# A change to a kernel

A Trainium2 kernel in raw Bass. Each change is traced through the code before it is run; then its result is given, and at the end why.

## The inputs

From the reference program:

~~~python
kernel_name = 'mk_flamingo_gated_d2_seqx_r4_58bd3a'
~~~

The reference program's inputs, by name, type and shape:

~~~text
x: float32 [8, 100, 512]
ctx_2048: float32 [8, 361, 512]
g_xattn: float32 [2]
g_ffn: float32 [2]
L0_xattn_wq: float32 [512, 2048]
L0_xattn_wk: float32 [512, 512]
L0_xattn_wv: float32 [512, 512]
L0_xattn_wo: float32 [2048, 512]
L0_xattn_wk_ctx: float32 [512, 512]
L0_xattn_wv_ctx: float32 [512, 512]
L0_xattn_q_norm_w: float32 [128]
L0_xattn_k_norm_w: float32 [128]
L0_ffn_w_fc: float32 [1280, 512]
L0_ffn_w_proj: float32 [512, 1280]
L1_xattn_Wq: float32 [512, 512]
L1_xattn_bq: float32 [512]
L1_xattn_Wkv: float32 [512, 1024]
L1_xattn_bkv: float32 [1024]
L1_xattn_Wp: float32 [512, 512]
L1_xattn_bp: float32 [512]
L1_ffn_gate_w: float32 [16, 512]
L1_ffn_w1: float32 [16, 512, 352]
L1_ffn_w2: float32 [16, 352, 512]
L1_ffn_sw1: float32 [1, 512, 352]
L1_ffn_sw2: float32 [1, 352, 512]
~~~

## The kernel

This version passes the check below. Parts that the changes do not touch are left out, as marked.

~~~python
from contextlib import ExitStack
import concourse.bass as bass
from concourse import mybir
F32 = mybir.dt.float32
BF16 = mybir.dt.bfloat16
ALU = mybir.AluOpType
ACT = mybir.ActivationFunctionType
AX = mybir.AxisListType.X
NB, T, D = 8, 100, 512
SC = 361
KC = D // 128
CROWS = (128, 128, 105)
NC = len(CROWS)
COFF = (0, 128, 256)
HQ, HKV, HD = 16, 4, 128
# ... lines 16 to 21 left out
FH = 1280
FC = FH // 128
HALF = NB // 2
H1, D1 = 16, 32
# ... lines 26 to 37 left out
def layer0_attention(nc, env, x, ctxT, wq, wk, wv, wo, wkc, wvc, qw, kw, cos, sin, gates):
    X, ident, gate = env["X"], env["ident"], env["gate"]
    with ExitStack() as ctx:
        def sb(name, shape, dt=F32):
            return ctx.enter_context(nc.sbuf_tensor("a_" + name, shape, dt))
        def ps(name, shape, dt=F32):
            return ctx.enter_context(nc.psum_tensor("a_" + name, shape, dt))
        def sem(name):
            return ctx.enter_context(nc.semaphore("a_" + name))
        wq_sb = sb("wq", [128, KC, HQ * HD])
# ... lines 48 to 51 left out
        xn, xnT = sb("xn", [T, D]), sb("xnT", [128, KC, T])
# ... lines 53 to 70 left out
        identb, mask = sb("identb", [T, T], BF16), sb("mask", [T, T], BF16)
        mx, nm = sb("mx", [T, HQ]), sb("nm", [T, HQ])
        den, rden = sb("den", [T, HQ]), sb("rden", [T, HQ])
# ... lines 74 to 78 left out
        pT = [ps(f"pT{i}", [128, 512]) for i in range(2)]
# ... lines 80 to 93 left out
        s_full, nm_ready = sem("s_full"), sem("nm_ready")
# ... lines 95 to 105 left out
        def _(sp):
            sp.dma_start(X[0:T], x.rearrange("b p d -> p b d")).then_inc(x_in, 16)
# ... lines 108 to 128 left out
        def _(pe):
            def piece(u, j, first=False):
# ... lines 131 to 149 left out
                if j <= KS or j == VS:
                    pe.wait_ge(piece_dve, DVEP * u + XT + 1)
                    n, lhs = T, [xnT[:, c, :] for c in range(KC)]
                else:
                    k = j - (K0 if j < VS else V0)
                    pe.wait_ge(ctx_in, 16 * (u + 1))
                    n, lhs = CROWS[k], [ctx_sb[:, c, COFF[k]:COFF[k] + CROWS[k]] for c in range(KC)]
# ... lines 157 to 186 left out
            def scores(b, h):
# ... lines 188 to 191 left out
                nc.tensor.matmul(pS[h % 2][0:T, SC:KEYS0], identb[:], mask[:], start=False, stop=True)\
                    .then_inc(s_full, 1)
# ... lines 194 to 210 left out
            def project_out(b, g):
                pe.wait_ge(av_done, 1 + HKV * b + g + 1)
                if g == 0:
                    pe.wait_ge(wo_in, 16)
                    pe.wait_ge(y_done, b + 1)
                for h in range(REP * g, REP * g + REP):
                    mm = nc.tensor.matmul(pY[0:T, :], aT[:, h, :], wo_sb[:, h, :], start=(h == 0), stop=(h == HQ - 1))
                if g == HKV - 1:
                    mm.then_inc(y_full, 1)
# ... lines 220 to 232 left out
            pe.sem_inc(pv_full, 2)
# ... lines 234 to 241 left out
        def _(act):
# ... lines 243 to 249 left out
            def batch(b, more):
                for g in range(HKV):
                    act.wait_ge(turn_full, TURNS * b + g + 1)
                    nc.scalar.copy(qT[:, REP * g:REP * (g + 1), :],
                                   pT[g % 2][:, 0:REP * T].rearrange("p (r t) -> p r t", r=REP)).then_inc(turn_free, 1)
                act.wait_ge(piece_dve, DVEP * b + DVEP)
                nc.scalar.activation(qsr[:], qss[:], ACT.Sqrt, bias=eps_rms[0:T, :])
                nc.scalar.activation(ksr[:], kss[:], ACT.Sqrt, bias=eps_rms[:, :]).then_inc(sqrt_done, 1)
                for j in range(VS, VS + 4):
# ... lines 259 to 261 left out
                    nc.scalar.copy(v_sb[0:n, c, :], pR[j % 2][0:n, :]).then_inc(piece_act, 1)
                for g in range(HKV):
                    act.wait_ge(turn_full, TURNS * b + 4 + g + 1)
                    nc.scalar.copy(kT[:, g, :], pT[g % 2][:, 0:KEYS0]).then_inc(turn_free, 1)
                for i in range(HQ + 2):
                    if i < HQ:
                        act.wait_ge(nm_ready, HQ * b + i + 1)
                        nc.scalar.activation(P[:, i % 3, :], pS[i % 2][0:T, 0:KEYS0], ACT.Exp, bias=nm[:, i:i + 1],
                                             scale=qscale[:, i:i + 1], accum_out=den[:, i:i + 1]).then_inc(exp_done, 1)
                    if more and SLOT.get(i, XT) != XT:
                        squares(b + 1, SLOT[i])
                    if i >= 2:
# ... lines 274 to 277 left out
                        nc.scalar.copy(PTs[:, h // REP % 2, :, h % REP * T:(h % REP + 1) * T],
                                       pT[h % 2][:, 0:4 * T].rearrange("p (c t) -> p c t", c=4)).then_inc(turn_free, 1)
            act.sem_inc(turn_free, 2)
            act.sem_inc(exp_done, 2)
# ... lines 282 to 284 left out
            nc.scalar.activation(std[:], mv[:, :, 1:2], ACT.Sqrt, bias=eps_ln[0:T, :]).then_inc(std_ready, 1)
# ... lines 286 to 291 left out
        def _(dve):
# ... lines 293 to 295 left out
            def rotate(dst, j, c_ap, s_ap):
# ... lines 297 to 305 left out
                nc.vector.tensor_tensor(dst, t1[:], t2[:], ALU.add).then_inc(piece_dve, 1)
# ... lines 307 to 329 left out
            def batch(b, more):
# ... lines 331 to 346 left out
                for i in range(HQ + 5):
                    if i < HQ:
                        dve.wait_ge(s_full, HQ * b + i + 1)
# ... lines 350 to 372 left out
                nc.vector.scalar_tensor_tensor(X[0:T, b, :], pY[0:T, :], gate[0:T, 0:1], X[0:T, b, :],
                                               ALU.mult, ALU.add).then_inc(y_done, 1)
            dve.sem_inc(av_done, 1)
            dve.sem_inc(y_done, 1)
# ... lines 377 to 383 left out
            dve.sem_inc(gate_ready, 1)
# ... lines 385 to 395 left out
            dve.sem_inc(var_ready, 1)
# ... lines 397 to 406 left out
def layer0_ffn(nc, env, w_fcT, w_projT):
    X, ident, gate = env["X"], env["ident"], env["gate"]
    N = HALF * T
    with ExitStack() as ctx:
        def sb(name, shape, dt=F32):
            return ctx.enter_context(nc.sbuf_tensor("b_" + name, shape, dt))
        def ps(name, shape, dt=F32):
            return ctx.enter_context(nc.psum_tensor("b_" + name, shape, dt))
        def sem(name):
            return ctx.enter_context(nc.semaphore("b_" + name))
        wf, wp = sb("wf", [128, KC * FH]), sb("wp", [128, FC * D])
# ... lines 418 to 421 left out
        mean, thr, nthr, scale = sb("mean", [128, 2]), sb("thr", [128, 2]), sb("nthr", [128, 2]), sb("scale", [128, 1])
# ... lines 423 to 435 left out
        q_ready = sem("q_ready")
# ... lines 437 to 451 left out
        def _(pe):
# ... lines 453 to 463 left out
            pe.wait_ge(q_ready, 1)
            pe.wait_ge(xlo_ready, NB)
            with pe.Fori(0, 2) as f:
# ... lines 467 to 475 left out
                pe.wait_ge(q_ready, 2)
# ... lines 477 to 487 left out
        def _(act):
            act.sem_inc(relu_ready, 2)
            act.wait_ge(var_ready, 1)
            nc.scalar.activation(std[:], mv[:, :, 1:2], ACT.Sqrt, bias=eps[:]).then_inc(std_ready, 1)
# ... lines 492 to 509 left out
            with act.Fori(0, 2) as f:
                for m in range(FC + 2):
# ... lines 512 to 515 left out
                    if 1 <= m <= FC:
                        act.wait_ge(sq_ready, 2 + FC * f + m)
                        nc.scalar.copy(hp[:, 0, m - 1, :], hid[:, (m - 1) % 2, :]).then_inc(hi_ready, 1)
                    if m >= 2:
                        act.wait_ge(rest_ready, 2 + FC * f + m - 1)
                        nc.scalar.copy(hp[:, 1, m - 2, :], rest[:, (m - 2) % 2, :]).then_inc(mid_ready, 1)
        @block.vector
        def _(dve):
            dve.sem_inc(o_done, 2)
# ... lines 525 to 531 left out
            dve.sem_inc(var_ready, 1)
# ... lines 533 to 569 left out
            for i, (w, q) in enumerate(((wf, qf), (wp, qp))):
# ... lines 571 to 573 left out
                nc.vector.scalar_tensor_tensor(q[:].rearrange("p c n -> p (c n)"), w[:], thr[:, i:i + 1], below[:],
                                               ALU.is_gt, ALU.subtract).then_inc(q_ready, 1)
                dve.drain()
            dve.sem_inc(sq_ready, 2)
            dve.sem_inc(rest_ready, 2)
            dve.sem_inc(lo_ready, 2)
            with dve.Fori(0, 2) as f:
# ... lines 581 to 597 left out
                for j in range(HALF):
                    dve.wait_ge(o_full, HALF * f + j + 1)
                    nc.vector.scalar_tensor_tensor(X[0:T, HALF * f + j, :], pO[j % 2][0:T, :], scale[0:T, :],
                                                   X[0:T, HALF * f + j, :], ALU.mult, ALU.add).then_inc(o_done, 1)
# ... lines 602 to 609 left out
def layer1_context(nc, env, ctxT, Wkv, bkv):
    X, mv, rstd = env["X"], env["mv"], env["rstd"]
    K3T, V, vstep = env["K3T"], env["V"], env["vstep"]
    NCH = NB * NC
    with ExitStack() as ctx:
        def sb(name, shape, dt=F32):
            return ctx.enter_context(nc.sbuf_tensor("c_" + name, shape, dt))
        def ps(name, shape, dt=F32):
            return ctx.enter_context(nc.psum_tensor("c_" + name, shape, dt))
        def sem(name):
            return ctx.enter_context(nc.semaphore("c_" + name))
# ... lines 621 to 624 left out
        Vf = sb("Vf", [128, NCH, D])
        bias = sb("bias", [128, 2 * D])
        kb, kq, rest = sb("kb", [128, D]), sb("kq", [128, D]), sb("rest", [128, D])
        absv = sb("absv", [128, D])
        amax, step, inv = sb("amax", [128, H1]), sb("step", [128, H1]), sb("inv", [128, H1])
        k3 = sb("k3", [128, 2, H1, 3 * D1], BF16)
        vmax, vall, vinv = sb("vmax", [128, D]), sb("vall", [128, D]), sb("vinv", [128, D])
        stats, std, eps = sb("stats", [T, 6]), sb("std", [T, NB, 1]), sb("eps", [T, 1])
        identb = env["identb"]
        pK = [ps(f"pK{i}", [128, 512]) for i in range(2)]
        pV = [ps(f"pV{i}", [128, 512]) for i in range(2)]
        pT = [[ps(f"pT{i}{j}", [128, 512]) for j in range(2)] for i in range(2)]
# ... lines 637 to 650 left out
        def _(sp):
# ... lines 652 to 654 left out
            sp.dma_start(bias[:], bkv.partition_broadcast(128)).then_inc(bias_in, 16)
            with sp.Fori(1, NB // 2) as w:
# ... lines 657 to 660 left out
        def _(pool):
            nc.gpsimd.memset(identb[:], 0.0)
            pool.drain()
            nc.gpsimd.affine_select(out=identb[:], in_=identb[:], compare_op=ALU.not_equal, fill=1.0, base=0,
# ... lines 665 to 668 left out
        def _(pe):
            def turn(w, k):
# ... lines 671 to 673 left out
                for j in range(2):
                    out = pT[k % 2][j][:].bitcast(BF16)
                    for r in range(8):
                        mm = nc.tensor.transpose(out[0:96, r * 128:r * 128 + n], k3[0:n, k % 2, 8 * j + r, :],
                                                 identb[0:n, 0:n])
                mm.then_inc(turned, 1)
            pe.sem_inc(turned, 2)
            pe.wait_ge(w_in, 16)
            pe.wait_ge(ident_ready, 1)
            with pe.Fori(0, NB // 2) as w:
                for k in range(BODY):
# ... lines 685 to 689 left out
                    for half, out in ((0, pK[k % 2]), (1, pV[k % 2])):
                        for d in range(KC):
                            mm = nc.tensor.matmul(out[0:n, :], ctx_sb[i][:, d, COFF[c]:COFF[c] + n],
                                                  wkv[:, d, half * D:(half + 1) * D], start=(d == 0), stop=(d == KC - 1))
# ... lines 694 to 698 left out
        def _(act):
            act.sem_inc(copied, 4)
            act.wait_ge(var_ready, 1)
            nc.scalar.activation(std[:], mv[:, :, 1:2], ACT.Sqrt, bias=eps[:]).then_inc(std_ready, 1)
            with act.Fori(0, NB // 2) as w:
                for k in range(BODY + 1):
                    if k < BODY:
# ... lines 706 to 708 left out
                        nc.scalar.copy(k3[0:n, k % 2, :, 0:D1], kq[0:n, :].rearrange("p (h d) -> p h d", d=D1))\
# ... lines 710 to 714 left out
                        nc.scalar.copy(k3[0:n, k % 2, :, D1:2 * D1], rest[0:n, :].rearrange("p (h d) -> p h d", d=D1))\
                            .then_inc(mid_ready, 1)
                    if k >= 1:
# ... lines 718 to 721 left out
                        for j in range(2):
                            nc.scalar.copy(K3T[:, 8 * j:8 * j + 8, bass.ds(at, n)],
                                           pT[q % 2][j][:].bitcast(BF16).rearrange("p (r t) -> p r t", t=128)[0:96, :, 0:n])\
                                .then_inc(copied, 1)
        @block.vector
        def _(dve):
            dve.sem_inc(kv_read, 2)
            dve.sem_inc(lo_ready, 1)
# ... lines 730 to 733 left out
            for b in range(NB):
                nc.vector.bn_stats(stats[:], X[0:T, b, :])
# ... lines 736 to 738 left out
            dve.sem_inc(var_ready, 1)
            dve.wait_ge(std_ready, 1)
            nc.vector.reciprocal(rstd[:], std[:])
            with dve.Fori(0, NB // 2) as w:
                for k in range(BODY):
                    i, c = k // NC, k % NC
                    n = CROWS[c]
                    heads = lambda t: t[0:n, :].rearrange("p (h d) -> p h d", d=D1)
                    wide = lambda t: t[0:n, :].unsqueeze(2).to_broadcast([n, H1, D1])
                    dve.wait_ge(kv_full, BODY * w + k + 1)
                    nc.vector.tensor_tensor(kb[0:n, :], pK[k % 2][0:n, :], bias[0:n, 0:D], ALU.add)
                    dve.drain()
                    nc.vector.tensor_reduce(amax[0:n, :], heads(kb), AX, ALU.max, apply_absolute_value=True)
                    dve.drain()
                    fake_quant_steps(nc, dve, amax[0:n, :], step[0:n, :], inv[0:n, :])
                    nc.vector.tensor_tensor(heads(kb), heads(kb), wide(inv), ALU.mult)
                    dve.drain()
                    nc.vector.tensor_scalar(kb[0:n, :], kb[0:n, :], MAGIC, -MAGIC, ALU.add, ALU.add)
                    dve.drain()
                    nc.vector.tensor_tensor(heads(kq), heads(kb), wide(step), ALU.mult).then_inc(kq_ready, 1)
                    ch = 2 * NC * w + NC * i + c
                    nc.vector.tensor_tensor(Vf[0:n, ch, :], pV[k % 2][0:n, :], bias[0:n, D:2 * D], ALU.add)\
                        .then_inc(kv_read, 1)
                    dve.drain()
                    dve.wait_ge(hi_ready, BODY * w + k + 1)
                    nc.vector.tensor_tensor(heads(rest), heads(kq), k3[0:n, k % 2, :, 0:D1], ALU.subtract)\
                        .then_inc(rest_ready, 1)
                    dve.wait_ge(abs_ready, BODY * w + k + 1)
                    nc.vector.tensor_tensor(vmax[0:n, :], absv[0:n, :], vmax[0:n, :], ALU.max)
                    dve.drain()
                    dve.wait_ge(mid_ready, BODY * w + k + 1)
                    nc.vector.tensor_tensor(k3[0:n, k % 2, :, 2 * D1:3 * D1], heads(rest), k3[0:n, k % 2, :, D1:2 * D1],
                                            ALU.subtract).then_inc(lo_ready, 1)
            dve.drain()
            dve.sem_inc(vmax_ready, 1)
            dve.wait_ge(vall_ready, 1)
            fake_quant_steps(nc, dve, vall[:], vstep[:], vinv[:])
            with dve.Fori(0, NB) as b:
                for c in range(NC):
                    n = CROWS[c]
                    v = Vf[0:n, NC * b + c, :]
                    nc.vector.tensor_tensor(v, v, vinv[0:n, :], ALU.mult)
                    dve.drain()
                    nc.vector.tensor_scalar(V[0:n, NC * b + c, :], v, MAGIC, -MAGIC, ALU.add, ALU.add)
def layer1_attention(nc, env, Wq, bq, Wp, bp):
    X, gate, ident, identb, mv, rstd = (env[k] for k in ("X", "gate", "ident", "identb", "mv", "rstd"))
    K3T, V, vstep = env["K3T"], env["V"], env["vstep"]
    PARTS = 3
    PW = -(-KEYS1 // PARTS)
    PIECE = [(s * PW, min(KEYS1, (s + 1) * PW) - s * PW) for s in range(PARTS)]
# ... lines 789 to 794 stand in the diff
        def ps(name, shape, dt=F32):
            return ctx.enter_context(nc.psum_tensor("d_" + name, shape, dt))
        def sem(name):
            return ctx.enter_context(nc.semaphore("d_" + name))
        wq, wp = sb("wq", [128, KC, D]), sb("wp", [128, KC, D])
        bq_sb, bp_sb = sb("bq", [T, D]), sb("bp", [T, D])
        xn, xnT = sb("xn", [T, D]), sb("xnT", [128, KC, T])
        qb = sb("qb", [T, D])
        amax, qinv = sb("amax", [T, H1]), sb("qinv", [T, H1])
# ... lines 804 to 821 stand in the diff
        rounded = sem("rounded")
        t_full = [sem("t0_full"), sem("t1_full")]
        t_free = [sem("t0_free"), sem("t1_free")]
# ... lines 825 to 851 stand in the diff
            return bank
        @block.sync
        def _(sp):
            sp.dma_start(wq[:], Wq.rearrange("(c p) n -> p c n", p=128)).then_inc(w_in, 16)
            sp.dma_start(bq_sb[:], bq.partition_broadcast(T)).then_inc(bias_in, 16)
            sp.dma_start(bp_sb[:], bp.partition_broadcast(T)).then_inc(bias_in, 16)
            sp.dma_start(wp[:], Wp.rearrange("(c p) n -> p c n", p=128)).then_inc(w_in, 16)
        @block.tensor
        def _(pe):
            def take(at, base, name):
                bank, k = at[name]
                pe.wait_ge(t_free[bank], base + k + 1)
                return bank
            def turn_x(at, base, t):
                bank = take(at, base, "x")
                pe.wait_ge(xn_ready, t + 1)
# ... lines 868 to 891 stand in the diff
                    n = min(512, keys - a)
                    mm = nc.tensor.matmul(pS[s][0:T, a:a + n], Q3T[:, h, :], K3T[:, h, key + a:key + a + n],
                                          start=True, stop=True)
                mm.then_inc(s_full[s], 1)
            def turn_probs(at, base, t, h, g):
                if g == 0:
                    pe.wait_ge(rounded, 2 + H1 * t + h + 1)
                bank = take(at, base, ("t", h, g))
                out = pT[bank][:].bitcast(BF16)
                for r in range(G):
                    ch = G * g + r
                    key = SC * (ch // NC) + COFF[ch % NC]
                    mm = nc.tensor.transpose(out[:, r * T:(r + 1) * T], I[:, h % 2, key:key + 128], identb[0:T, 0:T])
                mm.then_inc(t_full[bank], 1)
            def values(at, base, t, h):
                bank, k = at[("t", h, 2)]
                pe.wait_ge(t_free[bank], 1 + base + k + 1)
                bank = take(at, base, ("v", h))
                for ch in range(NCH):
                    n = CROWS[ch % NC]
                    mm = nc.tensor.matmul(pT[bank][0:T, 0:D1], IT[0:n, h % 2, ch, :], V[0:n, ch, h * D1:(h + 1) * D1],
                                          start=(ch == 0), stop=(ch == NCH - 1))
                mm.then_inc(t_full[bank], 1)
            def slot(at, base, t, h, new=None):
                for g in range(PARTS):
                    if new:
# ... lines 918 to 958 stand in the diff
                bank = full(act, at, base, "x")
# ... lines 960 to 981 stand in the diff
            def copy_probs(at, base, t, h):
                for g in range(3):
# ... lines 984 to 1035 stand in the diff
                fake_quant_steps(nc, dve, amax[:], qnew[:], qinv[:], SCALE)
                nc.vector.tensor_tensor(heads(qb), heads(qb), qinv[:].unsqueeze(2).to_broadcast([T, H1, D1]), ALU.mult)
                dve.drain()
                nc.vector.tensor_scalar(q3[:], heads(qb).unsqueeze(2).to_broadcast([T, H1, 3, D1]), MAGIC, -MAGIC,
                                        ALU.add, ALU.add).then_inc(q3_ready, 1)
            def steps(t):
                nc.vector.tensor_copy(qstep[:], qnew[:])
                nc.vector.tensor_scalar(nqstep[:], qnew[:], -1.0, None, ALU.mult)
                dve.drain()
            def maxima(t, h):
                first = PARTS * (h % 2)
                for s, (_, keys) in enumerate(PIECE):
                    dve.wait_ge(s_full[s], H1 * t + h + 1)
# ... lines 1049 to 1056 stand in the diff
                nc.vector.tensor_scalar(I[:, h % 2, 0:KEYS1], E[:, h % 2, :], MAGIC, -MAGIC, ALU.add, ALU.add)\
                    .then_inc(rounded, 1)
            def finish(t):
                nc.vector.tensor_reduce(rden[:], dsum[:], AX, ALU.add)
# ... lines 1061 to 1095 stand in the diff
                nc.vector.memset(I[:, i, KEYS1:KEYS1 + PAD], 0.0)
            dve.wait_ge(bias_in, 32)
# ... lines 1098 to 1112 stand in the diff
    GR, GS = 4, 4
    with ExitStack() as ctx:
        def sb(name, shape, dt=F32):
            return ctx.enter_context(nc.sbuf_tensor("e_" + name, shape, dt))
        def ps(name, shape, dt=F32):
            return ctx.enter_context(nc.psum_tensor("e_" + name, shape, dt))
        def sem(name):
            return ctx.enter_context(nc.semaphore("e_" + name))
        NW = 2
        w1_sb = [sb(f"w1{i}", [128, KC, EH]) for i in range(NW)]
        w2_sb = [sb(f"w2{i}", [128, len(EROWS), D]) for i in range(NW)]
        gw = sb("gw", [128, KC, NE])
        xn = sb("xn", [T, 2, D])
        xT = sb("xT", [128, KC, NB * T])
        hT = sb("hT", [128, 2, len(EROWS), N])
        stats, mv, eps = sb("stats", [T, 6]), sb("mv", [T, NB, 2]), sb("eps", [T, 1])
        std, rstd = sb("std", [T, NB, 1]), sb("rstd", [T, NB, 1])
        score = sb("score", [T, NB, NE])
        pair = sb("pair", [T, NB * GR, 6])
        gscore = sb("gscore", [T, NB, GR])
        grank, gcmp = sb("grank", [T, NB, GR]), sb("gcmp", [T, NB, GR])
        rank, cmp = sb("rank", [T, NB, NE]), sb("cmp", [T, NB, NE])
        total = sb("total", [T, NB, 1])
        weight = sb("weight", [T, NB, NE + 1])
        pH = [ps(f"pH{i}", [128, 512]) for i in range(3)]
        pO = [ps(f"pO{i}", [128, 512]) for i in range(4)]
# ... lines 1139 to 1152 left out
        def number(e, i):
            return e if isinstance(e, int) else NW * e + i
        @block.sync
        def _(sp):
# ... lines 1157 to 1163 left out
            with sp.Fori(1, NE // NW) as w:
# ... lines 1165 to 1170 left out
        def _(pe):
            pe.sem_inc(o_full, OPER)
            for b in range(NB):
# ... lines 1174 to 1176 left out
                for c in range(KC):
                    mm = nc.tensor.transpose(pX[b % 2][:, c * T:(c + 1) * T], xn[:, b % 2, c * 128:(c + 1) * 128],
                                             ident[0:T, 0:T])
# ... lines 1180 to 1187 left out
            def hidden_half(e, i, half):
                if half == 0:
                    pe.wait_ge(w_in[i], 48 * (e // NW + 1) if isinstance(e, int) else 48 * (e + 1))
# ... lines 1191 to 1212 left out
            with pe.Fori(0, NE // NW) as w:
# ... lines 1214 to 1217 left out
        def _(act):
            act.sem_inc(h_ready, 3)
            act.wait_ge(var_ready, 1)
            nc.scalar.activation(std[:], mv[:, :, 1:2], ACT.Sqrt, bias=eps[:]).then_inc(std_ready, 1)
            for b in range(NB):
                act.wait_ge(x_full, b + 1)
                nc.scalar.copy(xT[:, :, b * T:(b + 1) * T], pX[b % 2][:, 0:KC * T].rearrange("p (c t) -> p c t", c=KC))\
# ... lines 1225 to 1237 left out
            with act.Fori(0, NE // NW) as w:
# ... lines 1239 to 1242 left out
        def _(dve):
# ... lines 1244 to 1246 left out
            for b in range(NB):
                nc.vector.bn_stats(stats[:], X[0:T, b, :])
# ... lines 1249 to 1251 left out
            dve.sem_inc(var_ready, 1)
# ... lines 1253 to 1255 left out
            for b in range(NB):
                if b >= 2:
                    dve.wait_ge(x_full, b - 1)
                nc.vector.tensor_scalar(xn[:, b % 2, :], X[0:T, b, :], mv[:, b, 0:1], rstd[:, b, :],
# ... lines 1260 to 1262 left out
            op(nc.vector.tensor_tensor(pair[:, :, 0:3], s4[:, :, 0:3], s4[:, :, 1:4], ALU.add))
            op(nc.vector.tensor_tensor(pair[:, :, 3:5], s4[:, :, 0:2], s4[:, :, 2:4], ALU.add))
            op(nc.vector.tensor_tensor(pair[:, :, 5:6], s4[:, :, 0:1], s4[:, :, 3:4], ALU.add))
            op(nc.vector.tensor_reduce(gscore[:].rearrange("p b g -> p (b g)"), pair[:], AX, ALU.max))
            def rank_of(rank_, cmp_, v, n):
                op(nc.vector.memset(rank_[:], 0.0))
                for j in range(n):
                    if j + 1 < n:
                        nc.vector.tensor_tensor(cmp_[:, :, j + 1:n], v[:, :, j:j + 1].to_broadcast([T, NB, n - j - 1]),
                                                v[:, :, j + 1:n], ALU.is_ge)
                    if j:
                        nc.vector.tensor_tensor(cmp_[:, :, 0:j], v[:, :, j:j + 1].to_broadcast([T, NB, j]),
                                                v[:, :, 0:j], ALU.is_gt)
                    op(nc.vector.memset(cmp_[:, :, j:j + 1], 0.0))
                    op(nc.vector.tensor_tensor(rank_[:], rank_[:], cmp_[:], ALU.add))
            rank_of(grank, gcmp, gscore, GR)
            op(nc.vector.tensor_scalar(grank[:], grank[:], 2.0, None, ALU.is_lt))
            op(nc.vector.tensor_tensor(s4, s4, grank[:].rearrange("p b g -> p (b g)").unsqueeze(2)
                                       .to_broadcast([T, NB * GR, GS]), ALU.mult))
# ... lines 1282 to 1284 left out
            op(nc.vector.tensor_reduce(total[:], score[:], AX, ALU.add))
            op(nc.vector.tensor_scalar(total[:], total[:], 1e-20, None, ALU.add))
            op(nc.vector.reciprocal(total[:], total[:]))
            op(nc.vector.memset(weight[:], 1.0))
            op(nc.vector.tensor_tensor(weight[:, :, 0:NE], score[:], total[:].to_broadcast([T, NB, NE]), ALU.mult))
            op(nc.vector.tensor_scalar(weight[:], weight[:], gate[0:T, 3:4], None, ALU.mult))
            dve.sem_inc(o_done, 4)
            def expert(e, i):
                at = number(e, i)
                for k in range(NB):
                    dve.wait_ge(o_full, OPER + OPER * at + k + 1)
                    nc.vector.scalar_tensor_tensor(X[0:T, k, :], pO[k % 4][0:T, :], weight[:, k, bass.ds(at, 1)],
                                                   X[0:T, k, :], ALU.mult, ALU.add).then_inc(o_done, 1)
                dve.drain()
                dve.sem_inc(w_used[i], 1)
            with dve.Fori(0, NE // NW) as w:
# ... lines 1301 to 1303 left out
def build(nc, dram, out, stop="E"):
    with ExitStack() as ctx:
        X = ctx.enter_context(nc.sbuf_tensor("X", [128, NB, D], F32))
        ident = ctx.enter_context(nc.sbuf_tensor("ident", [128, 128], F32))
        gate = ctx.enter_context(nc.sbuf_tensor("gate", [128, 4], F32))
        env = {"X": X, "ident": ident, "gate": gate}
        layer0_attention(nc, env, dram["x"], dram["ctxT"], dram["wq"], dram["wk"], dram["wv"], dram["wo"],
# ... lines 1311 to 1313 left out
        with ExitStack() as inner:
            def sb(name, shape, dt=F32):
                env[name] = inner.enter_context(nc.sbuf_tensor(name, shape, dt))
            sb("mv", [T, NB, 2])
            sb("rstd", [T, NB, 1])
            sb("identb", [128, 128], BF16)
            sb("vstep", [128, D])
# ... lines 1321 to 1327 left out
def store_out(nc, env, out):
    X = env["X"]
    with ExitStack() as ctx:
# ... lines 1331 to 1333 left out
        def _(sp):
            sp.dma_start(out.rearrange("b p d -> p b d"), X[0:T]).then_inc(stored, 16)
# ... lines 1336 to 1375 left out
~~~

## The check

Each version is built for the chip and then run in the instruction-level simulator with its race detector on. The run must end, and the outputs must be finite and agree with the reference within bounds. A version can fail by a data race, a semaphore race, a deadlock, NaN or inf, wrong values, a read of memory that it has not written, or a refusal by the build. The simulator fills memory that was never written with NaN and refuses most reads of bytes that still belong to an earlier tile.

## Change 1, to the kernel above

~~~diff
--- before.py
+++ after.py
@@ -789,6 +789,8 @@
     LN255 = 5.541263545158426
     SCALE = float(D1) ** -0.5
     NCH, G = NB * NC, 8
+    HEADS = ((0, 6), (6, 11), (11, 16))
+    COLS = [(a * D1, b * D1) for a, b in HEADS]
     with ExitStack() as ctx:
         def sb(name, shape, dt=F32):
             return ctx.enter_context(nc.sbuf_tensor("d_" + name, shape, dt))
@@ -804,18 +806,19 @@
         qnew, qstep, nqstep = sb("qnew", [T, H1]), sb("qstep", [T, H1]), sb("nqstep", [T, H1])
         q3 = sb("q3", [T, H1, 3, D1], BF16)
         Q3T = sb("Q3T", [96, H1, T], BF16)
-        mx, nm, den, rden = sb("mx", [T, 2 * PARTS]), sb("nm", [T, 2]), sb("den", [T, H1, PARTS]), sb("rden", [T, H1, 1])
+        mx, nm, den, rden = sb("mx", [T, 2 * PARTS]), sb("nm", [T, 2, 2]), sb("den", [T, H1, PARTS]), sb("rden", [T, H1, 1])
         dsum = sb("dsum", [T, H1, PARTS])
         top = sb("top", [T, 1])
         E = sb("E", [T, 2, KEYS1])
         PAD = 128 - CROWS[-1]
         I = sb("I", [T, 2, KEYS1 + PAD], BF16)
         IT = sb("IT", [128, 2, NCH, T], BF16)
-        O, OT, y = sb("O", [T, D]), sb("OT", [128, KC, T]), sb("y", [T, D])
+        O, On, OT, y = sb("O", [T, D]), sb("On", [T, D]), sb("OT", [128, KC, T]), sb("y", [T, D])
         pS = [ps(f"pS{s}", [128, 1024]) for s in range(PARTS)]
         pT = [ps(f"pT{i}", [128, 512]) for i in range(2)]
         w_in, bias_in = sem("w_in"), sem("bias_in")
         xn_ready, xnT_ready, q3_ready, q_ready = sem("xn_s"), sem("xnT_s"), sem("q3_s"), sem("q_s")
+        O_read = sem("O_read")
         s_full = [sem(f"s{s}_full") for s in range(PARTS)]
         e_done = [sem(f"e{s}_done") for s in range(PARTS)]
         nm_ready = sem("nm_ready")
@@ -825,27 +828,26 @@
         o_done, O_ready = sem("o_done"), sem("O_ready")
         OT_ready = sem("OT_s")
         block = ctx.enter_context(nc.Block())
-        FIRST = ["x", "q", "q3a", "q3b"]
         LAG = 2
-        def unit(h):
-            return [("t", h, 0), ("t", h, 1), ("t", h, 2), ("v", h)]
-        def order(more):
+        OUT = {4: "o", 5: "y0", 6: "y1", 7: "y2"}
+        NEXT = {8: "x", 9: "q0", 10: "q1", 11: "q2", 14: "q3a", 16: "q3b"}
+        FIRST = ["x", "q0", "q1", "q2", "q3a", "q3b"]
+        LAST = ["last_o", "last_y0", "last_y1", "last_y2"]
+        def extra(i, first, more):
+            return (None if first else OUT.get(i)) or (NEXT.get(i) if more else None)
+        def order(first, more):
             out = []
-            for i in range(LAG, H1):
-                if more and i == 4:
-                    out.append("x")
-                if more and i == 6:
-                    out.append("q")
-                out += unit(i - LAG)
-            if more:
-                out += ["q3a", "q3b"]
-            for h in range(H1 - LAG, H1):
-                out += unit(h)
-            return out + ["o", "y"]
+            for i in range(LAG, H1 + LAG):
+                out += [("t", i - LAG, g) for g in range(PARTS)] + [("v", i - LAG)]
+                if extra(i, first, more):
+                    out.append(extra(i, first, more))
+            return out if more else out + LAST
         def places(names):
             return {name: (n % 2, n // 2) for n, name in enumerate(names)}
-        PER = len(order(True)) // 2
-        assert len(order(True)) % 2 == 0
+        START, PER0, PER = len(FIRST) // 2, len(order(True, True)) // 2, len(order(False, True)) // 2
+        assert len(FIRST) % 2 == 0 and len(order(True, True)) % 2 == 0 and len(order(False, True)) % 2 == 0
+        def uses(t, first, more):
+            return places(order(first, more)), START if first else START + PER0 + PER * (t - 1)
         def full(eng, at, base, name):
             bank, k = at[name]
             eng.wait_ge(t_full[bank], base + k + 1)
@@ -868,24 +870,38 @@
                 for c in range(KC):
                     mm = nc.tensor.transpose(pT[bank][:, c * T:(c + 1) * T], xn[:, c * 128:(c + 1) * 128], ident[0:T, 0:T])
                 mm.then_inc(t_full[bank], 1)
-            def project_q(at, base, t):
-                bank = take(at, base, "q")
-                pe.wait_ge(xnT_ready, t + 1)
+            def project(at, base, name, part, lhs, w):
+                a, b = COLS[part]
+                bank = take(at, base, name)
                 for c in range(KC):
-                    mm = nc.tensor.matmul(pT[bank][0:T, :], xnT[:, c, :], wq[:, c, :], start=(c == 0), stop=(c == KC - 1))
+                    mm = nc.tensor.matmul(pT[bank][0:T, 0:b - a], lhs[:, c, :], w[:, c, a:b], start=(c == 0), stop=(c == KC - 1))
                 mm.then_inc(t_full[bank], 1)
-            def turn_q(at, base, t):
-                pe.wait_ge(q3_ready, t + 1)
-                for j, name in enumerate(("q3a", "q3b")):
-                    bank = take(at, base, name)
-                    out = pT[bank][:].bitcast(BF16)
-                    for r in range(8):
-                        mm = nc.tensor.transpose(out[0:96, r * T:(r + 1) * T],
-                                                 q3[:, 8 * j + r, :, :].rearrange("p a d -> p (a d)"), identb[0:T, 0:T])
-                    mm.then_inc(t_full[bank], 1)
+            def project_q(at, base, t, part):
+                if part == 0:
+                    pe.wait_ge(xnT_ready, t + 1)
+                project(at, base, f"q{part}", part, xnT, wq)
+            def turn_q(at, base, t, j):
+                if j == 0:
+                    pe.wait_ge(q3_ready, t + 1)
+                bank = take(at, base, ("q3a", "q3b")[j])
+                out = pT[bank][:].bitcast(BF16)
+                for r in range(8):
+                    mm = nc.tensor.transpose(out[0:96, r * T:(r + 1) * T],
+                                             q3[:, 8 * j + r, :, :].rearrange("p a d -> p (a d)"), identb[0:T, 0:T])
+                mm.then_inc(t_full[bank], 1)
+            def turn_O(at, base, t, name="o"):
+                pe.wait_ge(O_ready, t + 1)
+                bank = take(at, base, name)
+                for c in range(KC):
+                    mm = nc.tensor.transpose(pT[bank][:, c * T:(c + 1) * T], On[:, c * 128:(c + 1) * 128], ident[0:T, 0:T])
+                mm.then_inc(t_full[bank], 1)
+            def project_O(at, base, t, part, name="y"):
+                if part == 0:
+                    pe.wait_ge(OT_ready, t + 1)
+                project(at, base, f"{name}{part}", part, OT, wp)
             def scores(t, h, s):
-                if h == 0 and s == 0:
-                    pe.wait_ge(q_ready, 2 * (t + 1))
+                if h % 8 == 0 and s == 0:
+                    pe.wait_ge(q_ready, 2 * t + h // 8 + 1)
                 pe.wait_ge(e_done[s], H1 * t + h + 1)
                 key, keys = PIECE[s]
                 for a in range(0, keys, 512):
@@ -918,41 +934,40 @@
                         scores(*new, g)
                     turn_probs(at, base, t, h, g)
                 values(at, base, t, h)
-            def project_out(at, base, t):
-                pe.wait_ge(O_ready, t + 1)
-                bank = take(at, base, "o")
-                for c in range(KC):
-                    mm = nc.tensor.transpose(pT[bank][:, c * T:(c + 1) * T], O[:, c * 128:(c + 1) * 128], ident[0:T, 0:T])
-                mm.then_inc(t_full[bank], 1)
-                bank = take(at, base, "y")
-                pe.wait_ge(OT_ready, t + 1)
-                for c in range(KC):
-                    mm = nc.tensor.matmul(pT[bank][0:T, :], OT[:, c, :], wp[:, c, :], start=(c == 0), stop=(c == KC - 1))
-                mm.then_inc(t_full[bank], 1)
-            def tile(t, more):
-                at, base = places(order(more)), PER * t + len(FIRST) // 2
-                for i in range(LAG, H1):
-                    if more and i == 4:
+            def tile(t, first, more):
+                at, base = uses(t, first, more)
+                for i in range(LAG, H1 + LAG):
+                    new = (t, i) if i < H1 else (t + 1, i - H1)
+                    slot(at, base, t, i - LAG, new if i < H1 or more else None)
+                    use = extra(i, first, more)
+                    if use == "o":
+                        turn_O(at, base, t - 1)
+                    elif use in ("y0", "y1", "y2"):
+                        project_O(at, base, t - 1, int(use[1]))
+                    elif use == "x":
                         turn_x(at, base, t + 1)
-                    if more and i == 6:
-                        project_q(at, base, t + 1)
-                    slot(at, base, t, i - LAG, (t, i))
-                if more:
-                    turn_q(at, base, t + 1)
-                for i in range(LAG):
-                    slot(at, base, t, H1 - LAG + i, (t + 1, i) if more else None)
-                project_out(at, base, t)
+                    elif use in ("q0", "q1", "q2"):
+                        project_q(at, base, t + 1, int(use[1]))
+                    elif use:
+                        turn_q(at, base, t + 1, 0 if use == "q3a" else 1)
+                if not more:
+                    turn_O(at, base, t, "last_o")
+                    for part in range(3):
+                        project_O(at, base, t, part, "last_y")
             pe.wait_ge(w_in, 32)
             at = places(FIRST)
             turn_x(at, 0, 0)
-            project_q(at, 0, 0)
-            turn_q(at, 0, 0)
+            for part in range(3):
+                project_q(at, 0, 0, part)
+            for j in range(2):
+                turn_q(at, 0, 0, j)
             for i in range(LAG):
                 for s in range(PARTS):
                     scores(0, i, s)
-            with pe.Fori(0, NB - 1) as t:
-                tile(t, True)
-            tile(NB - 1, False)
+            tile(0, True, True)
+            with pe.Fori(1, NB - 1) as t:
+                tile(t, False, True)
+            tile(NB - 1, False, False)
         @block.scalar
         def _(act):
             def copy_x(at, base, t):
@@ -960,22 +975,24 @@
                 nc.scalar.copy(xnT[:], pT[bank][:, 0:KC * T].rearrange("p (c t) -> p c t", c=KC)).then_inc(t_free[bank], 1)
                 act.drain()
                 act.sem_inc(xnT_ready, 1)
-            def copy_q(at, base, t):
-                if not (isinstance(t, int) and t == 0):
-                    act.wait_ge(s_full[PARTS - 1], H1 * t)
-                for j, name in enumerate(("q3a", "q3b")):
-                    bank = full(act, at, base, name)
-                    nc.scalar.copy(Q3T[:, 8 * j:8 * j + 8, :],
-                                   pT[bank][:].bitcast(BF16)[0:96, 0:8 * T].rearrange("p (r t) -> p r t", t=T))\
-                        .then_inc(t_free[bank], 1)
+            def copy_q(at, base, t, j):
+                bank = full(act, at, base, ("q3a", "q3b")[j])
+                nc.scalar.copy(Q3T[:, 8 * j:8 * j + 8, :],
+                               pT[bank][:].bitcast(BF16)[0:96, 0:8 * T].rearrange("p (r t) -> p r t", t=T))\
+                    .then_inc(t_free[bank], 1)
                 act.drain()
-                act.sem_inc(q_ready, 2)
+                act.sem_inc(q_ready, 1)
+            def copy_O(at, base, name="o"):
+                bank = full(act, at, base, name)
+                nc.scalar.copy(OT[:], pT[bank][:, 0:KC * T].rearrange("p (c t) -> p c t", c=KC)).then_inc(t_free[bank], 1)
+                act.drain()
+                act.sem_inc(OT_ready, 1)
             def exps(t, h, between=None):
                 act.wait_ge(nm_ready, H1 * t + h + 1)
                 act.wait_ge(rounded, H1 * t + h + 1)
                 for s, (key, keys) in enumerate(PIECE):
                     nc.scalar.activation(E[:, h % 2, key:key + keys], pS[s][0:T, 0:keys], ACT.Exp,
-                                         bias=nm[:, h % 2:h % 2 + 1], scale=qstep[:, h:h + 1],
+                                         bias=nm[:, h % 2, 0:1], scale=nm[:, h % 2, 1:2],
                                          accum_out=den[:, h, s:s + 1]).then_inc(e_done[s], 1)
                     if s == 1 and between:
                         between()
@@ -984,52 +1001,56 @@
                     bank = full(act, at, base, ("t", h, g))
                     nc.scalar.copy(IT[:, h % 2, G * g:G * (g + 1), :].rearrange("p r t -> p (r t)").bitcast(F32),
                                    pT[bank][:, 0:G * T // 2]).then_inc(t_free[bank], 1)
-            def outputs(at, base, t, h):
+            def outputs(at, base, t, h, first=True):
+                if h == 0 and not first:
+                    act.wait_ge(O_read, t)
                 bank = full(act, at, base, ("v", h))
                 nc.scalar.copy(O[:, h * D1:(h + 1) * D1], pT[bank][0:T, 0:D1]).then_inc(t_free[bank], 1)
-            def tile(t, more):
-                at, base = places(order(more)), PER * t + len(FIRST) // 2
-                for i in range(LAG, H1):
-                    if more and i == 4:
+            def tile(t, first, more):
+                at, base = uses(t, first, more)
+                for i in range(LAG, H1 + LAG):
+                    copy_probs(at, base, t, i - LAG)
+                    if i < H1 or more:
+                        new = (t, i) if i < H1 else (t + 1, i - H1)
+                        exps(*new, lambda: outputs(at, base, t, i - LAG, first))
+                    else:
+                        outputs(at, base, t, i - LAG)
+                    use = extra(i, first, more)
+                    if use == "o":
+                        copy_O(at, base)
+                    elif use == "x":
                         copy_x(at, base, t + 1)
-                    copy_probs(at, base, t, i - LAG)
-                    exps(t, i, lambda: outputs(at, base, t, i - LAG))
-                if more:
-                    copy_q(at, base, t + 1)
-                for i in range(LAG):
-                    h = H1 - LAG + i
-                    copy_probs(at, base, t, h)
-                    if more:
-                        exps(t + 1, i, lambda: outputs(at, base, t, h))
-                    else:
-                        outputs(at, base, t, h)
+                    elif use in ("q3a", "q3b"):
+                        copy_q(at, base, t + 1, 0 if use == "q3a" else 1)
                 act.drain()
                 act.sem_inc(o_done, 1)
-                bank = full(act, at, base, "o")
-                nc.scalar.copy(OT[:], pT[bank][:, 0:KC * T].rearrange("p (c t) -> p c t", c=KC)).then_inc(t_free[bank], 1)
-                act.drain()
-                act.sem_inc(OT_ready, 1)
+                if not more:
+                    copy_O(at, base, "last_o")
             for s in range(PARTS):
                 act.sem_inc(e_done[s], 1)
             for i in range(2):
                 act.sem_inc(t_free[i], 1)
             at = places(FIRST)
             copy_x(at, 0, 0)
-            copy_q(at, 0, 0)
+            for j in range(2):
+                copy_q(at, 0, 0, j)
             for i in range(LAG):
                 exps(0, i)
-            with act.Fori(0, NB - 1) as t:
-                tile(t, True)
-            tile(NB - 1, False)
+            tile(0, True, True)
+            with act.Fori(1, NB - 1) as t:
+                tile(t, False, True)
+            tile(NB - 1, False, False)
         @block.vector
         def _(dve):
             heads = lambda t_: t_[:].rearrange("p (h d) -> p h d", d=D1)
             def normalise(t):
                 nc.vector.tensor_scalar(xn[:], X[0:T, t, :], mv[:, t, 0:1], rstd[:, t, :], ALU.subtract, ALU.mult)\
                     .then_inc(xn_ready, 1)
-            def quantise_q(at, base, t):
-                bank = full(dve, at, base, "q")
-                nc.vector.tensor_tensor(qb[:], pT[bank][0:T, :], bq_sb[:], ALU.add).then_inc(t_free[bank], 1)
+            def take_q(at, base, part):
+                a, b = COLS[part]
+                bank = full(dve, at, base, f"q{part}")
+                nc.vector.tensor_tensor(qb[:, a:b], pT[bank][0:T, 0:b - a], bq_sb[:, a:b], ALU.add).then_inc(t_free[bank], 1)
+            def quantise_q():
                 dve.drain()
                 nc.vector.tensor_reduce(amax[:], heads(qb), AX, ALU.max, apply_absolute_value=True)
                 dve.drain()
@@ -1049,8 +1070,9 @@
                     nc.vector.tensor_reduce(mx[:, first + s:first + s + 1], pS[s][0:T, 0:keys], AX, ALU.max)
                 dve.drain()
                 nc.vector.tensor_reduce(top[:], mx[:, first:first + PARTS], AX, ALU.max)
-                dve.drain()
-                nc.vector.tensor_scalar(nm[:, h % 2:h % 2 + 1], top[:], nqstep[:, h:h + 1], LN255, ALU.mult, ALU.add)\
+                nc.vector.tensor_copy(nm[:, h % 2, 1:2], qstep[:, h:h + 1])
+                dve.drain()
+                nc.vector.tensor_scalar(nm[:, h % 2, 0:1], top[:], nqstep[:, h:h + 1], LN255, ALU.mult, ALU.add)\
                     .then_inc(nm_ready, 1)
             def rounds(t, h):
                 dve.wait_ge(e_done[PARTS - 1], 1 + H1 * t + h + 1)
@@ -1061,35 +1083,49 @@
                 dve.drain()
                 nc.vector.reciprocal(rden[:], rden[:])
                 dve.wait_ge(o_done, t + 1)
-                nc.vector.tensor_tensor(O[:], O[:], vstep[0:T, :], ALU.mult)
-                dve.drain()
-                nc.vector.tensor_tensor(heads(O), heads(O), rden[:].to_broadcast([T, H1, D1]), ALU.mult)\
+                nc.vector.tensor_tensor(On[:], O[:], vstep[0:T, :], ALU.mult).then_inc(O_read, 1)
+                dve.drain()
+                nc.vector.tensor_tensor(heads(On), heads(On), rden[:].to_broadcast([T, H1, D1]), ALU.mult)\
                     .then_inc(O_ready, 1)
-            def tile(t, more):
-                at, base = places(order(more)), PER * t + len(FIRST) // 2
-                for i in range(LAG, H1):
-                    if more and i == 6:
-                        quantise_q(at, base, t + 1)
-                    maxima(t, i)
-                    rounds(t, i - 1)
-                    if more and i == 2:
+            def add_O(at, base, t, part, name="y"):
+                a, b = COLS[part]
+                bank = full(dve, at, base, f"{name}{part}")
+                nc.vector.tensor_tensor(y[:, a:b], pT[bank][0:T, 0:b - a], bp_sb[:, a:b], ALU.add).then_inc(t_free[bank], 1)
+                dve.drain()
+                nc.vector.scalar_tensor_tensor(X[0:T, t, a:b], y[:, a:b], gate[0:T, 1:2], X[0:T, t, a:b], ALU.mult, ALU.add)
+            def tile(t, first, more):
+                at, base = uses(t, first, more)
+                for i in range(LAG, H1 + LAG):
+                    if i == H1:
+                        nc.vector.tensor_copy(dsum[:, 0:H1 - 1, :], den[:, 0:H1 - 1, :])
+                        if more:
+                            steps(t + 1)
+                    if i < H1:
+                        maxima(t, i)
+                    elif more:
+                        maxima(t + 1, i - H1)
+                    if i == LAG and not first:
+                        finish(t - 1)
+                    if i <= H1:
+                        rounds(t, i - 1)
+                    elif more:
+                        rounds(t + 1, i - 1 - H1)
+                    if i == H1:
+                        nc.vector.tensor_copy(dsum[:, H1 - 1:H1, :], den[:, H1 - 1:H1, :])
+                    if i == LAG and more:
                         normalise(t + 1)
-                dve.wait_ge(e_done[PARTS - 1], 1 + H1 * t + H1)
-                nc.vector.tensor_copy(dsum[:], den[:])
-                if more:
-                    steps(t + 1)
-                    maxima(t + 1, 0)
-                rounds(t, H1 - 1)
-                if more:
-                    maxima(t + 1, 1)
-                    rounds(t + 1, 0)
-                else:
+                    use = extra(i, first, more)
+                    if use in ("y0", "y1", "y2"):
+                        add_O(at, base, t - 1, int(use[1]))
+                    elif use in ("q0", "q1", "q2"):
+                        take_q(at, base, int(use[1]))
+                        if use == "q2":
+                            quantise_q()
+                if not more:
                     dve.drain()
-                finish(t)
-                bank = full(dve, at, base, "y")
-                nc.vector.tensor_tensor(y[:], pT[bank][0:T, :], bp_sb[:], ALU.add).then_inc(t_free[bank], 1)
-                dve.drain()
-                nc.vector.scalar_tensor_tensor(X[0:T, t, :], y[:], gate[0:T, 1:2], X[0:T, t, :], ALU.mult, ALU.add)
+                    finish(t)
+                    for part in range(3):
+                        add_O(at, base, t, part, "last_y")
                 dve.drain()
             dve.sem_inc(rounded, 2)
             for i in range(2):
@@ -1098,15 +1134,18 @@
             dve.drain()
             normalise(0)
             at = places(FIRST)
-            quantise_q(at, 0, 0)
+            for part in range(3):
+                take_q(at, 0, part)
+            quantise_q()
             dve.drain()
             steps(0)
             maxima(0, 0)
             maxima(0, 1)
             rounds(0, 0)
-            with dve.Fori(0, NB - 1) as t:
-                tile(t, True)
-            tile(NB - 1, False)
+            tile(0, True, True)
+            with dve.Fori(1, NB - 1) as t:
+                tile(t, False, True)
+            tile(NB - 1, False, False)
 def layer1_moe(nc, env, gate_wT, w1, w2):
     X, gate, ident = env["X"], env["gate"], env["ident"]
     N = HALF * T
~~~

### Trace

1. The diff, hunk by hunk.
- Constants: `HEADS`, `COLS` = (0,192), (192,352), (352,512).
- Buffers: `nm` becomes [T,2,2]; `On` [T,D] is new; semaphore `O_read` is new.
- Plan: `OUT`, `NEXT`, `FIRST` (6 names), `LAST`, `extra`, `order`, `START/PER0/PER`, `uses`. It sets the use numbers of the two `pT` banks.
- PE: `project` in three column parts, `turn_q` split in halves, `turn_O` on `On`, `project_O`; `scores` waits `q_ready` at h = 0 and 8; `tile` reordered; tile 0 peeled.
- ACT: `copy_q` split and its `s_full` wait removed, `copy_O`, exp operands from `nm`, `outputs` waits `O_read`, `tile`.
- DVE: `take_q`, `quantise_q`, the copy into `nm[...,1]`, `finish` into `On`, `add_O`, `tile` with `dsum` copied in two pieces and the explicit `e_done` wait removed.

2. Use numbers. `FIRST` has 6 names, so `START` = 3 per bank. `order(True, True)` has 64 + 6 = 70, `PER0` = 35. `order(False, True)` has 64 + 4 + 6 = 74, `PER` = 37. The bases are 3 for t=0 from `START`, and 38 for t=1, 75 for t=2 and 260 for t=7 from `START + PER0 + PER * (t - 1)`. All even counts, so each tile starts on bank 0. The last tile has 64 + 4 + 4 = 72 names, with `last_` names distinct from "o", "y0". PE emits slot then extra at each i, exactly as `order` lists them. The counts agree.

3. Can two engines' increments of `t_free` be mixed up? ACT frees t, v, x, q3 and o; DVE frees q and y. Prologue bank 0: x waits 1, q1 waits 2, q3a waits 3; bank 1: q0, q2, q3b likewise. `take` requires `base + k + 1`, meaning every earlier use of that bank is freed before the next is written, so only one release is outstanding per bank. DVE's first increment also follows ACT's initial one through PE's wait. Closed, and the same waits keep PE, ACT and DVE out of one `pT` bank together.

4. Can the new extras deadlock? Take i=9 of a middle tile. PE runs scores(9), transposes of head 7, values(7), then q0, needing `xnT_ready` t+2, which ACT gives at the end of its i=8. DVE runs maxima(9), rounds(8), then waits for q0. PE's values(7) needs ACT's `copy_probs(7)`, which precedes exps(9); the transposes need rounded(7), done at DVE's i=8. The bank of q0 is that of ("t",7,2), already freed by the wait in `values`. Nothing PE needs lies behind DVE's wait.
At i=4 "o" needs `O_ready` t, from `finish(t-1)` at DVE's i=2; `y0` at i=5 needs `OT_ready` t, from ACT's end of i=4. q3a at i=14 needs `quantise_q` from i=11. scores(t+1,0) at i=16 needs `q_ready` 2(t+1)+1: prologue 2, plus 1 for q3a in tile 0 gives 3. Closed.

5. ACT's `act.wait_ge(O_read, t)` inside exps(t,2), reached after piece 1. `finish(t-1)` on DVE follows maxima(t,2) and precedes rounds(t,1). It waits `o_done` ≥ t, given at the end of ACT's tile t-1. It does not need exps(t,2). At t=1 one finish has incremented `O_read` to 1; at t=7 seven have. The increment rides on `tensor_tensor(On[:], O[:], ...)`, the only read of `O`, so head 0's overwrite and the later heads behind it are ordered. No cycle and no race.

6. Is `On` overwritten while PE reads it? `finish(t)` runs in tile t+1 at i=2; `turn_O(t-1)` ran in tile t at i=4, and DVE has since waited for y0, later on PE. The Trainium skill's TensorE page has matmuls start and complete in program order, so that wait covers it. The in-place second multiply follows `dve.drain()`, and `O_ready` rides on it. `OT` is rewritten by `copy_O` only after the next "o" transposes, later on PE than the previous y2. At the end, `OT_ready` reaches 8, as `project_O` for t=7 asks.

7. The removed `s_full` wait in `copy_q`. Heads 0–7 of `Q3T` are rewritten after q3a at the end of i=14; scores(t,7) were issued at i=7. Heads 8–15 follow q3b at the end of i=16; scores(t,15) were at i=15. The `full` wait on those later transposes covers both under PE's order. The `q_ready` wait at h=8 asks 2t+2, provided by `copy_q` j=1 after `act.drain()`. Closed.

8. `steps(t+1)` now runs at i=16 while exps(t,15) may still be running. Does ACT read a changed `qstep`? It now reads `nm[:, h % 2, 1:2]`, and `qstep` is read by DVE alone. `maxima` writes that column, drains, then increments `nm_ready` on the bias write. Reusing slot h%2 needs exp h-2 finished: `s_full` for h implies PE passed `e_done[s]` for exp h-1. Column 1 is written before its first read in exps(0,0). `steps` precedes maxima(t+1,0), and maxima(t,15) precedes it. Operand [T,1] fp32 is a legal per-partition scale.

9. `dsum`. Columns 0–14 are copied at i=16; rounds(t,14) at i=15 waited `e_done[2]` for exp 14, and ACT increments after its earlier pieces. Can exps(t+1,0) overwrite `den[:,0]` too early? It waits for `nm_ready` from maxima(t+1,0), which contains drains after the copy. Column 15 is copied after rounds(t,15), whose wait is 1+16t+16. Its next writer is exps(t+1,15), gated by a much later maxima. `finish(t)` comes after the tile-end drain, or the drain in the last tile. Good.

10. DVE buffers and edges. The three `take_q` parts cover 0–512 of `qb`, and `quantise_q` opens with a drain. `q3` is rewritten at i=11, after DVE has waited on scores later than the previous q3b. `xn` is rewritten at i=2, after turn_x and q uses of the previous tile were awaited. `add_O` covers all columns of `X` row t-1, with a drain between the sum and the gated add; t-1 runs 0..5 in the loop, 6 and 7 in the last tile. Rounds go (t,15) at i=16, (t+1,0) at i=17, then (t+1,1) at the next i=2, none skipped. `I` reuse still has copy_probs(h-2) ahead of exps(h), and rounds waits that exp.

11. Legality and space. Matmul outputs are 192 or 160 fp32 columns in one bank, and each consumer reads only the written widths. The [T,D] `On` adds 2048 bytes per partition and `nm` 8. With bf16 assumed for `K3T` and `V`, whose allocations are left out, the passing total is near 219,600 bytes; the new one near 221,650, against 229,376 physical bytes. It already passes the 208 KiB figure, so the reserve cannot apply as stated under that assumption; about 7.7 KB remains.

12. Weighing. No unordered access, missing increment or cyclic wait was found. The riskiest new access is `outputs` overwriting `O` while DVE's finish of the previous tile reads it; `act.wait_ge(O_read, t)` closes it. Residual risks are the unseen allocations and the expression `t - 1` in indices. The forecast is that the version passes.

Verdict before the run: it passes the check (chance of passing: 86 in 100).

### Result

The version failed with a data race.

~~~text
RaceCondition: Single-core race (core 0)
WRITE(d_nqstep) without proper synchronization with prior op READ(d_nqstep) which is DVE instruction #1496, but this WRITE is only synchronized with DVE instructions through #1495.
Prior Instruction I-8043 : DVE TensorScalarPtr out=[dt.float32@d_nm_set+2:[[4, 100], [1, 1]]] in=[dt.float32@d_top_set:[[1, 100], [1, 1]], dt.float32@d_nqstep_set+15:[[16, 100], [1, 1]], 5.541263545158426] op0=AluOpType.mult reverse0=False op1=AluOpType.add reverse1=False apply_transpose=False is_tensor_scalar_addr=False is_scalar_tensor_tensor=False is_tensor_tensor_scan=False negate_second_output=False  update:S[d_nm_ready]++1
Current Instruction I-8048 : DVE TensorScalarPtr out=[dt.float32@d_nqstep_set:[[16, 100], [1, 16]]] in=[dt.float32@d_qnew_set:[[16, 100], [1, 16]], -1] op0=AluOpType.mult reverse0=False op1=AluOpType.bypass reverse1=False apply_transpose=False is_tensor_scalar_addr=False is_scalar_tensor_tensor=False is_tensor_tensor_scan=False negate_second_output=False 
~~~

## Trying a fix

The message names a write-after-read race inside DVE. Prior I-8043 is the last instruction of `maxima(t, 15)`: it reads `nqstep` at +15 and writes `nm` at +2, head 15's bias. Current I-8048 is the `nqstep` write in `steps`, ordered only after #1495, not #1496. Between them come `rounds(t, 14)`, which waits for exp 14 only, the `dsum` copy of columns 0 to 14 and the `qstep` copy; none is a drain. The change dropped the explicit wait for `1 + H1 * t + H1`, exp 15, whose `nm_ready` wait had covered #1496. A repair needs that read complete before `steps(t + 1)` writes. A `dve.drain()` directly before the call supplies it without waiting for exp 15. The `qstep` read precedes a drain in `maxima`, and `steps(0)` has its own drain before it.

~~~diff
--- before.py
+++ after.py
@@ -1100,4 +1100,5 @@
                         nc.vector.tensor_copy(dsum[:, 0:H1 - 1, :], den[:, 0:H1 - 1, :])
                         if more:
+                            dve.drain()
                             steps(t + 1)
                     if i < H1:
~~~

The drain completes head 15's bias instruction before either step table is rewritten, in tile 0 and in the loop; the last tile makes no such call. It adds no semaphore count, buffer or cross-engine wait, so no new cycle arises. The reused DVE buffers `mx`, `top`, `rden`, `dsum`, `On`, `y`, `qb` and `qnew` each have a drain between uses. What remains is a fault that the first one hid, possibly in left-out lines. Chance of passing: 88 in 100.

The patched version passed the check.

The run confirms that a drain before `steps(t + 1)` closes the fault, and the check finds no second one; the patched version was not run on a chip. The patch cures it with a real ordering and keeps every part of the change. Restoring the removed `e_done` wait there would also order the pair, at the price of waiting for exp 15.

## Why change 1 failed

The rule that decides the case, which the message applies, is that issue order on the Vector engine does not order a compute instruction's write after an earlier compute instruction's read; a drain or a wait that implies the read's completion does. Before the change, exp 15 could start only after head 15's `nm_ready`, so the wait for exp 15 supplied that.

Chip harm is not settled: the Trainium skill's VectorE page measures read-after-write, where one intervening operation removed the stale read, and three operations stand here.

The trace in hindsight. Step 8 went wrong. It followed `qstep` out of the Scalar engine's reach and then closed with "`steps` precedes maxima(t+1,0), and maxima(t,15) precedes it", taking program order on the Vector engine as completion order. It never looked at `nqstep`, which `steps` also rewrites and which `maxima` reads after its last drain.

Step 1 listed the removed `e_done` wait, but step 9 tested its loss only for `den` and `dsum`. Walking back from `nc.vector.tensor_scalar(nqstep[:], qnew[:], -1.0, None, ALU.mult)` to the last reader of `nqstep` finds no drain and no wait that implies head 15's `nm_ready`. That was visible in the printed lines. Step 12's forecast of a pass rests on that gap.

The use numbers in step 2 recount correctly, and the patched version's pass agrees with them. Step 11's byte totals rest on an assumption it states and do not bear on the fault.

To carry over. When a change removes a wait or drain in raw Bass, list every buffer read or rewritten after it, same-engine accesses outside TensorE included, and find for each earlier conflicting access a remaining drain or a semaphore wait that implies its completion.
